# A change to a kernel

A Trainium2 kernel in raw Bass. Each change is traced through the code before it is run; then its result is given, and at the end why.

## The inputs

The reference program's inputs, by name, type and shape:

~~~text
x: float32 [128, 128, 256]
adj: int32 [128, 128, 128]
L0_gnn_weight: float32 [3, 256, 256]
L0_gnn_w_ih: float32 [768, 256]
L0_gnn_w_hh: float32 [768, 256]
L0_gnn_b_ih: float32 [768]
L0_gnn_b_hh: float32 [768]
L1_gnn_W: float32 [256, 256]
L1_gnn_a: float32 [1, 512]
~~~

## The kernel

This version passes the check below. Parts that the changes do not touch are left out, as marked.

~~~python
from contextlib import ExitStack
import concourse.bass as bass
from concourse import mybir
F32 = mybir.dt.float32
F32R = mybir.dt.float32r
F16 = mybir.dt.float16
I32 = mybir.dt.int32
ALU = mybir.AluOpType
ACT = mybir.ActivationFunctionType
AX_X = mybir.AxisListType.X
P = 128
D = 256
KC = D // P
GROUP = 4
T = GROUP * P
LAYERS = 3
GATES = 3 * KC
ALPHA = 0.2
EPS = 1e-5
MASKED = -1e30
HSCALE = 2048.0
STEPS = ("hn0", "r0", "in0", "z0", "hn1", "r1", "in1", "z1")
SIDE = {
    (0, 0): [("residual", 1, 0, -1)],
    (0, 1): [("first_transpose", 1, 0, 0)],
    (0, 2): [("residual", 1, 1, -1)],
    (0, 3): [("first_transpose", 1, 1, 0)],
    (0, 4): [("att_transpose", 0, 0, -1)],
    (0, 5): [("neighbours", 1, 0, 0, 0)],
    (0, 6): [("neighbours", 1, 0, 1, 0)],
    (0, 7): [("att_transpose", 0, 1, -1), ("norm_att", 1, -1)],
    (1, 0): [("project", 0, 0, -1)],
    (1, 1): [("transpose", 0, 1, 0, 0)],
    (1, 2): [("project", 0, 1, -1)],
    (1, 3): [("project", 0, 2, -1)],
    (1, 4): [("transpose", 0, 1, 1, 0)],
    (1, 5): [("neighbours", 0, 1, 0, 0), ("project", 0, 3, -1)],
    (1, 6): [("neighbours", 0, 1, 1, 0), ("att_transpose", 1, 0, -1)],
    (1, 7): [("att_transpose", 1, 1, -1)],
    (2, 0): [("scores", 0, -1)],
    (2, 1): [("transpose", 1, 1, 0, 0)],
    (2, 2): [("project", 1, 0, -1)],
    (2, 3): [("project", 1, 1, -1)],
    (2, 4): [("transpose", 1, 1, 1, 0)],
    (2, 5): [("neighbours", 1, 1, 0, 0), ("project", 1, 2, -1)],
    (2, 6): [("neighbours", 1, 1, 1, 0), ("project", 1, 3, -1)],
    (2, 7): [("probs_transpose", 0, -1)],
    (3, 0): [("attend", 0, 0, -1)],
    (3, 1): [("transpose", 0, 2, 0, 0)],
    (3, 2): [("attend", 0, 1, -1)],
    (3, 3): [("scores", 1, -1)],
    (3, 4): [("transpose", 0, 2, 1, 0)],
    (3, 5): [("neighbours", 0, 2, 0, 0)],
    (3, 6): [("neighbours", 0, 2, 1, 0)],
    (3, 7): [("probs_transpose", 1, -1)],
    (4, 0): [("attend", 1, 0, -1)],
    (4, 1): [("transpose", 1, 2, 0, 0)],
    (4, 2): [("attend", 1, 1, -1)],
    (4, 3): [("norm_gnn", 0, 1)],
    (4, 4): [("transpose", 1, 2, 1, 0)],
    (4, 5): [("neighbours", 1, 2, 0, 0)],
    (4, 6): [("neighbours", 1, 2, 1, 0)],
    (5, 0): [("residual", 0, 0, 0)],
    (5, 1): [("first_transpose", 0, 0, 1)],
    (5, 2): [("residual", 0, 1, 0)],
    (5, 3): [("first_transpose", 0, 1, 1)],
    (5, 4): [("norm_att", 0, 0)],
    (5, 5): [("neighbours", 0, 0, 0, 1)],
    (5, 6): [("neighbours", 0, 0, 1, 1)],
    (5, 7): [("norm_gnn", 1, 1)],
}
PROLOGUE = [("norm_gnn", 0, 0), ("first_transpose", 0, 0, 0), ("first_transpose", 0, 1, 0),
            ("neighbours", 0, 0, 0, 0), ("neighbours", 0, 0, 1, 0), ("norm_gnn", 1, 0)]
def per_group(p, a):
    return p * 2 + a + 1
def per_chunk(p, a, c):
    return p * 4 + 2 * a + c + 1
def per_graph(p, a, b):
    return p * 8 + 4 * a + b + 1
def per_gate(p, a, layer, c):
    return p * 12 + 4 * layer + 2 * a + c + 1
def per_later_layer(p, a, layer, c):
    return p * 8 + 4 * (layer - 1) + 2 * a + c + 1
def per_load(p):
    return p * 16 + 16
def wait_reached(engine, semaphore, count):
    if not (isinstance(count, int) and count < 1):
        engine.wait_ge(semaphore, count)
def graph_blocks(nc, x, adj, weight, w_ih, w_hh, b_ih, b_hh, att_w, att_a, out):
# ... lines 90 to 93 left out
    with ctx:
        def sb(name, shape, dtype):
            return ctx.enter_context(nc.sbuf_tensor(name, shape, dtype))
        def sem(name):
            return ctx.enter_context(nc.semaphore(name))
# ... lines 99 to 111 left out
        with ExitStack() as setup:
            def tmp(name, shape, dtype=F32):
                return setup.enter_context(nc.sbuf_tensor(name, shape, dtype))
# ... lines 115 to 121 left out
            banks = [setup.enter_context(nc.psum_tensor(f"setup_bank{i}", [P, 512], F32)) for i in range(4)]
            loaded = setup.enter_context(nc.semaphore("loaded"))
            ident_ready = setup.enter_context(nc.semaphore("ident_ready"))
            bank_full = setup.enter_context(nc.semaphore("bank_full"))
            hi_ready = setup.enter_context(nc.semaphore("hi_ready"))
            bank_read = setup.enter_context(nc.semaphore("bank_read"))
            bias_step = setup.enter_context(nc.semaphore("bias_step"))
            LOADS = 7
# ... lines 130 to 135 left out
            COLS = (slice(0, 2 * D), slice(2 * D, 3 * D))
            HALF = (slice(0, 3 * P), slice(3 * P, 6 * P))
            with nc.Block() as block:
                @block.sync
                def _(sp):
                    sp.dma_start(raw_ih[:], w_ih.rearrange("(c p) e -> p c e", p=P)).then_inc(loaded, 16)
                    sp.dma_start(raw_w[:], weight.rearrange("l (c p) e -> p l c e", p=P)).then_inc(loaded, 16)
                    sp.dma_start(raw_hh[:], w_hh.rearrange("(c p) e -> p c e", p=P)).then_inc(loaded, 16)
                    sp.dma_start(raw_att[:], att_w.rearrange("(c p) f -> p c f", p=P)).then_inc(loaded, 16)
                    with nc.allow_non_contiguous_dma(reason="small vectors, once"):
                        sp.dma_start(att_col[:], att_a.rearrange("o (w k p) -> p (o w) k", w=2, p=P)).then_inc(loaded, 16)
                        sp.dma_start(bih[:], b_ih.rearrange("(c p) -> p c", p=P)).then_inc(loaded, 16)
                        sp.dma_start(bhh[:], b_hh.rearrange("(c p) -> p c", p=P)).then_inc(loaded, 16)
                @block.gpsimd
                def _(pool):
                    nc.gpsimd.memset(ident[:], 0.0).then_inc(ident_ready, 1)
                    nc.gpsimd.memset(quarter, 0.25)
                    nc.gpsimd.memset(per_d, 1.0 / D)
                    nc.gpsimd.memset(eps, EPS)
                    nc.gpsimd.memset(minus_half, -0.5)
                    pool.wait_ge(ident_ready, 1)
                    nc.gpsimd.affine_select(out=ident[:], in_=ident[:], compare_op=ALU.not_equal, fill=1.0, base=0,
                                            pattern=[[-1, P]], channel_multiplier=1).then_inc(ident_ready, 1)
# ... lines 159 to 202 left out
                def _(act):
                    for n, fill in enumerate(fills):
                        if fill[0] in ("ih", "w"):
                            continue
                        hi, _, scale = split_target(*fill)
                        act.wait_ge(bank_full, n + 1)
                        nc.scalar.activation(hi, banks[n % 4][:, 0:hi.shape[-1]], ACT.Copy,
                                             scale=scale).then_inc(hi_ready, 1)
                @block.vector
                def _(dve):
                    for n, (what, where, which) in enumerate(fills):
                        dve.wait_ge(bank_full, n + 1)
                        bank = banks[n % 4]
                        if what == "ih":
                            nc.vector.tensor_copy(ih_t[:, where, HALF[which]], bank[:, 0:3 * P]).then_inc(bank_read, 1)
                        elif what == "w":
                            nc.vector.tensor_copy(w_t[:, where, which, :], bank[:, 0:D]).then_inc(bank_read, 1)
                        else:
                            hi, lo, scale = split_target(what, where, which)
                            dve.wait_ge(hi_ready, n - plain + 1)
                            nc.vector.scalar_tensor_tensor(lo, bank[:, 0:lo.shape[-1]], scale, hi.bitcast(F32),
                                                           ALU.mult, ALU.subtract).then_inc(bank_read, 1)
                    nc.vector.tensor_tensor(b_rz[:], bih[:, 0:4], bhh[:, 0:4], ALU.add).then_inc(bias_step, 1)
                    dve.wait_ge(bias_step, 1)
                    nc.vector.tensor_scalar(b_rz[:], b_rz[:], 0.5, None, ALU.mult)
                    nc.vector.tensor_scalar(b_hn[:], bhh[:, 4:6], 0.5, None, ALU.mult)
        def both(name, shape, dtype):
            return [sb(f"{name}{a}", shape, dtype) for a in range(2)]
# ... lines 231 to 235 left out
        ht = both("ht", [P, KC, T], F32)
        ht_hi = [both(f"ht_hi{q}_", [P, KC, T], F32R) for q in range(2)]
        ht_lo = [both(f"ht_lo{q}_", [P, KC, T], F32R) for q in range(2)]
# ... lines 239 to 264 left out
        KINDS = ("gnn", "att")
# ... lines 266 to 268 left out
        def bank(name):
            return ctx.enter_context(nc.psum_tensor(name, [P, 512], F32))
# ... lines 271 to 285 left out
        ht_hi_ready, first_ht_hi_ready = sem("ht_hi_ready"), sem("first_ht_hi_ready")
# ... lines 287 to 291 left out
        rn_ready, n_pre_ready, diff_ready, zdiff_ready, h_ready = (sem("rn_ready"), sem("n_pre_ready"),
                                                                   sem("diff_ready"), sem("zdiff_ready"),
                                                                   sem("h_ready"))
        ht_lo_ready, first_ht_lo_ready = sem("ht_lo_ready"), sem("first_ht_lo_ready")
# ... lines 296 to 304 left out
        LN_STEPS = 10
# ... lines 306 to 309 left out
        def dram_group(view, index):
            return view[bass.ds(index, 1)].rearrange("n t b d -> (n t) b d")
        def exists(p):
            return not isinstance(p, int) or 0 <= p < pairs
        def slots(p, gate, side):
            for slot in range(2 * LAYERS):
                for step in range(len(STEPS)):
                    if exists(p):
                        gate(p, slot % 2, slot // 2, STEPS[step][:-1], step // 4)
                    for stage, *which, offset in SIDE.get((slot, step), ()):
                        if exists(p + offset) and (exists(p) or offset < 0):
                            side[stage](p + offset, *which)
        def all_pairs(engine, gate, side):
            for stage, *which, _ in PROLOGUE:
                side[stage](0, *which)
            slots(0, gate, side)
            with engine.Fori(1, pairs - 1) as p:
                slots(p, gate, side)
            slots(pairs - 1, gate, side)
            slots(pairs, gate, side)
        with nc.Block() as block:
            @block.sync
            def _(sp):
                def load_gnn(p, a):
                    index = sp.snap(p * 2 + a)
                    wait_reached(sp, relu_gnn_ready, per_group(p - 1, a))
                    sp.dma_start(x_in[a][:], dram_group(x_v, index)).then_inc(x_in_loaded[a], 16)
                    wait_reached(sp, adj_s_ready, per_group(p - 1, a))
                    sp.dma_start(adj_in[a][:], dram_group(adj_v, index)).then_inc(adj_in_loaded[a], 16)
                def store(p, a):
                    index = sp.snap(p * 2 + a)
                    sp.wait_ge(out_ready, per_chunk(p, a, 1))
                    sp.dma_start(dram_group(out_v, index), x_res[a][:]).then_inc(out_stored[a], 16)
                def load_att(p, a):
                    index = sp.snap(p * 2 + a)
                    wait_reached(sp, out_stored[a], per_load(p - 1))
                    sp.dma_start(x_res[a][:], dram_group(x_v, index)).then_inc(x_res_loaded[a], 16)
                    wait_reached(sp, mask_ready, per_group(p - 1, a))
                    sp.dma_start(adj_att[a][:], dram_group(adj_v, index)).then_inc(adj_att_loaded[a], 16)
                def pair(p):
                    for a in range(2):
                        if exists(p + 1):
                            load_gnn(p + 1, a)
                    for a in range(2):
                        if exists(p - 1):
                            store(p - 1, a)
                        load_att(p, a)
                load_gnn(0, 0)
                load_gnn(0, 1)
                pair(0)
                with sp.Fori(1, pairs - 1) as p:
                    pair(p)
                pair(pairs - 1)
                for a in range(2):
                    store(pairs - 1, a)
                for a in range(2):
                    sp.wait_ge(out_stored[a], per_load(pairs - 1))
            @block.tensor
            def _(pe):
# ... lines 369 to 373 left out
                def gate(p, a, layer, name, c):
                    n = per_gate(p, a, layer, c)
                    row = {"hn": 4, "r": 0, "in": 4, "z": 2}[name] + c
                    cols = slice(row * P, (row + 1) * P)
                    from_h = [(wh_hi[:, k, cols], wh_lo[:, k, cols], ht_hi[layer % 2][a][:, k, :],
                               ht_lo[layer % 2][a][:, k, :]) for k in range(KC)]
                    from_nb = [(wi_hi[:, layer, k, cols], wi_lo[:, layer, k, cols], nb_hi[a][:, k, :],
                                nb_lo[a][:, k, :]) for k in range(KC)]
                    if name == "hn":
                        if c == 0 and layer == 0:
                            pe.wait_ge(first_ht_lo_ready, per_chunk(p, a, 1))
                        elif c == 0:
                            pe.wait_ge(ht_lo_ready, per_later_layer(p, a, layer, 1))
                        wait_reached(pe, hn_ready, n - 1)
                        products(hn_bank[:], from_h).then_inc(hn_done, 1)
                    elif name == "r":
                        wait_reached(pe, tanh_r_ready, n - 1)
                        if c == 0:
                            pe.wait_ge(nb_lo_ready, per_gate(p, a, layer, 1))
                        products(r_bank[:], from_h + from_nb).then_inc(r_done, 1)
                    elif name == "in":
                        wait_reached(pe, n_pre_ready, n - 1)
                        products(in_bank[:], from_nb).then_inc(in_done, 1)
                    else:
                        wait_reached(pe, tanh_z_ready, n - 1)
                        products(z_bank[:], from_h + from_nb).then_inc(z_done, 1)
# ... lines 400 to 403 left out
                def columns_of(source, b):
                    return source[:, b * P:(b + 1) * P]
                def first_transpose(p, a, c):
                    pe.wait_ge(relu_gnn_ready, per_group(p, a))
                    wait_reached(pe, first_ht_lo_ready, per_chunk(p, a, c) - 1)
                    wait_reached(pe, x1_ready, per_chunk(p - 1, a, c))
                    group_transposes(relu_gnn, lambda s, b: s[:, b, c * P:(c + 1) * P]).then_inc(first_t_done, 1)
                def transpose(p, a, layer, c):
                    pe.wait_ge(h_ready, per_gate(p, a, layer - 1, c))
                    wait_reached(pe, h_lo_ready, per_later_layer(p, a, layer, c) - 1)
                    if layer == 1 and a == 0 and c == 0:
                        pe.wait_ge(first_ht_lo_ready, per_chunk(p, 1, 1))
                    if layer == 1 and c == 0:
                        wait_reached(pe, ut_lo_ready, per_chunk(p - 1, a, 1))
                    group_transposes(ht[a][:, c, :], columns_of).then_inc(t_done, 1)
                def residual(p, a, c):
                    pe.wait_ge(h_ready, per_gate(p, a, LAYERS - 1, c))
                    wait_reached(pe, x1_ready, per_chunk(p, a, c) - 1)
                    if a == 0 and c == 0:
                        pe.wait_ge(h_lo_ready, per_later_layer(p, 1, 2, 1))
                    if exists(p + 1) and (a, c) != (0, 0):
                        before = (0, 0) if a == 0 else ((0, 1) if c == 0 else (1, 0))
                        pe.wait_ge(first_ht_lo_ready, per_chunk(p + 1, *before))
                    group_transposes(ht[a][:, c, :], columns_of).then_inc(res_t_done, 1)
                def att_transpose(p, a, c):
                    pe.wait_ge(relu_att_ready, per_group(p, a))
                    wait_reached(pe, ut_lo_ready, per_chunk(p, a, c) - 1)
# ... lines 431 to 434 left out
                    if a == 1 and c == 0 and exists(p + 1):
                        pe.wait_ge(h_lo_ready, per_later_layer(p + 1, 0, 1, 1))
                    group_transposes(relu_att, lambda s, b: s[:, b, c * P:(c + 1) * P]).then_inc(att_t_done, 1)
                def neighbours(p, a, layer, c):
                    n = per_gate(p, a, layer, c)
                    if layer == 0:
                        pe.wait_ge(first_h_lo_ready, per_group(p, a))
                        pe.wait_ge(adj_s_ready, per_group(p, a))
                    else:
                        pe.wait_ge(h_lo_ready, per_later_layer(p, a, layer, c))
                    wait_reached(pe, nb_lo_ready, n - 1)
                    for b in range(GROUP):
# ... lines 447 to 450 left out
                    last.then_inc(nb_done, 1)
                def project(p, a, b):
                    pe.wait_ge(ut_lo_ready, per_chunk(p, a, 1))
                    wait_reached(pe, wh_lo_ready, per_graph(p, a, b) - 1)
                    if a == 0 and b == 0:
                        wait_reached(pe, out_ready, per_chunk(p - 1, 1, 1))
                    nodes = slice(b * P, (b + 1) * P)
                    products(w_bank[:, 0:D + 2],
                             [(ut_hi[:, k, nodes], ut_lo[:, k, nodes], wa_hi[:, k, :], wa_lo[:, k, :])
                              for k in range(KC)]).then_inc(wh_done, 1)
                def scores(p, a):
                    pe.wait_ge(wh_lo_ready, per_graph(p, a, GROUP - 1))
                    wait_reached(pe, pt_lo_ready, per_group(p, a) - 1)
                    for b in range(GROUP):
                        last = nc.tensor.transpose(s_bank[:, b * P:(b + 1) * P],
                                                   s12[a][:, b, 1:2].broadcast_to([P, P]), ident[:])
                    last.then_inc(s2_done, 1)
                def probs_transpose(p, a):
                    pe.wait_ge(prob_ready, per_group(p, a))
                    for b in range(GROUP):
                        last = nc.tensor.transpose(s_bank[:, b * P:(b + 1) * P], prob[:, b, :], ident[:])
                    last.then_inc(probs_t_done, 1)
                def attend(p, a, half):
                    pe.wait_ge(pt_lo_ready, per_group(p, a))
                    wait_reached(pe, out_ready, per_chunk(p, a, half) - 1)
                    if a == 0 and half == 0:
                        pe.wait_ge(wh_lo_ready, per_graph(p, 1, GROUP - 1))
                    for i in range(2):
                        b = 2 * half + i
                        last = products(w_bank[:, i * D:(i + 1) * D],
                                        [(pt_hi[:, b, :], pt_lo[:, b, :], wh_out_hi[a][:, b, :], wh_out_lo[a][:, b, :])])
                    last.then_inc(attend_done, 1)
                all_pairs(pe, gate, {
                    "norm_gnn": lambda p, a: None, "norm_att": lambda p, a: None,
                    "first_transpose": first_transpose, "transpose": transpose, "residual": residual,
                    "att_transpose": att_transpose, "neighbours": neighbours, "project": project, "scores": scores,
                    "probs_transpose": probs_transpose, "attend": attend})
            @block.scalar
            def _(act):
                def gate(p, a, layer, name, c):
                    n = per_gate(p, a, layer, c)
                    if name == "hn":
                        act.wait_ge(hn_done, n)
                        wait_reached(act, rn_ready, n - 2)
                        nc.scalar.activation(hn_b[c][:], hn_bank[:], ACT.Identity,
                                             bias=b_hn[:, c:c + 1]).then_inc(hn_ready, 1)
                        if c == 1:
                            new_h_hi(p, a, layer, 0)
                    elif name == "r":
                        act.wait_ge(r_done, n)
                        wait_reached(act, rn_ready, n - 2)
                        nc.scalar.activation(tanh_r[c][:], r_bank[:], ACT.Tanh, bias=b_rz[:, c:c + 1],
                                             scale=0.5).then_inc(tanh_r_ready, 1)
                    elif name == "in":
                        act.wait_ge(n_pre_ready, n)
                        wait_reached(act, h_ready, n - 2)
                        nc.scalar.activation(n_out[c][:], n_pre[c][:], ACT.Tanh,
                                             bias=bih[:, 4 + c:5 + c]).then_inc(n_ready, 1)
                    else:
                        act.wait_ge(z_done, n)
                        wait_reached(act, zdiff_ready, n - 2)
                        nc.scalar.activation(tanh_z[c][:], z_bank[:], ACT.Tanh, bias=b_rz[:, 2 + c:3 + c],
                                             scale=0.5).then_inc(tanh_z_ready, 1)
                        if c == 1:
                            new_h_hi(p, a, layer, 1)
                def new_h_hi(p, a, layer, c):
                    if layer < LAYERS - 1:
                        act.wait_ge(h_ready, per_gate(p, a, layer, c))
                        nc.scalar.activation(ht_hi[(layer + 1) % 2][a][:, c, :], ht[a][:, c, :],
                                             ACT.Copy).then_inc(ht_hi_ready, 1)
                def norm(kind, source, target, ready):
                    rstd, shift = ln[kind][7], ln[kind][9]
                    for b in range(GROUP):
                        last = nc.scalar.activation(target[:, b, :], source[:, b, :], ACT.Relu,
                                                    bias=shift[:, b:b + 1], scale=rstd[:, b:b + 1])
                    last.then_inc(ready, 1)
                def norm_gnn(p, a):
                    wait_reached(act, first_t_done, per_chunk(p, a, 0) - 1)
                    wait_reached(act, first_h_lo_ready, per_group(p, a) - 1)
                    act.wait_ge(ln_step["gnn"], per_group(p, a) * LN_STEPS)
                    norm("gnn", x_in[a], relu_gnn, relu_gnn_ready)
                    wait_reached(act, nb_done, per_gate(p - 1, a, 2, 1))
                    act.wait_ge(relu_gnn_ready, per_group(p, a))
                    for c in range(KC):
                        last = nc.scalar.activation(h_hi[a][:, c], relu_gnn[:, :, c * P:(c + 1) * P], ACT.Copy,
                                                    scale=HSCALE)
                    last.then_inc(first_h_hi_ready, 1)
                def norm_att(p, a):
                    wait_reached(act, att_t_done, per_chunk(p, a, 0) - 1)
                    act.wait_ge(ln_step["att"], per_group(p, a) * LN_STEPS)
                    norm("att", x_res[a], relu_att, relu_att_ready)
                def first_transpose(p, a, c):
                    act.wait_ge(first_t_done, per_chunk(p, a, c))
                    nc.scalar.activation(ht[a][:, c, :], t_bank[:], ACT.Copy)
                    nc.scalar.activation(ht_hi[0][a][:, c, :], t_bank[:], ACT.Copy).then_inc(first_ht_hi_ready, 1)
                def transpose(p, a, layer, c):
                    act.wait_ge(t_done, per_later_layer(p, a, layer, c))
                    nc.scalar.activation(h_hi[a][:, c].rearrange("p b t -> p (b t)"), t_bank[:], ACT.Copy,
                                         scale=HSCALE).then_inc(h_hi_ready, 1)
                def neighbours(p, a, layer, c):
                    act.wait_ge(nb_done, per_gate(p, a, layer, c))
                    nc.scalar.activation(nb_hi[a][:, c, :], nb_bank[:], ACT.Copy).then_inc(nb_hi_ready, 1)
                def att_transpose(p, a, c):
                    act.wait_ge(att_t_done, per_chunk(p, a, c))
                    wait_reached(act, wh_done, per_graph(p, a, 0) - 1)
                    nc.scalar.activation(ut_hi[:, c, :], t_bank[:], ACT.Copy).then_inc(ut_hi_ready, 1)
                def project(p, a, b):
                    act.wait_ge(wh_done, per_graph(p, a, b))
                    nc.scalar.activation(wh_out_hi[a][:, b, :], w_bank[:, 0:D], ACT.Copy).then_inc(wh_hi_ready, 1)
                def scores(p, a):
                    act.wait_ge(minus_max_ready, per_group(p, a))
                    wait_reached(act, probs_t_done, per_group(p, a) - 1)
                    for b in range(GROUP):
                        last = nc.scalar.activation(prob[:, b, :], score[:, b, :], ACT.Exp,
                                                    bias=minus_max[:, b:b + 1], accum_out=row_sum[:, b:b + 1])
                    last.then_inc(prob_ready, 1)
                def probs_transpose(p, a):
                    act.wait_ge(probs_t_done, per_group(p, a))
                    nc.scalar.activation(pt_hi[:].rearrange("p b t -> p (b t)"), s_bank[:],
                                         ACT.Copy).then_inc(pt_hi_ready, 1)
                all_pairs(act, gate, {
                    "norm_gnn": norm_gnn, "norm_att": norm_att, "first_transpose": first_transpose,
                    "transpose": transpose, "residual": lambda p, a, c: None, "att_transpose": att_transpose,
                    "neighbours": neighbours, "project": project, "scores": scores,
                    "probs_transpose": probs_transpose, "attend": lambda p, a, half: None})
            @block.vector
            def _(dve):
                def low_part(lo, whole, hi, ready):
                    nc.vector.tensor_tensor(lo, whole, hi.bitcast(F32), ALU.subtract).then_inc(ready, 1)
                def gate(p, a, layer, name, c):
                    n = per_gate(p, a, layer, c)
                    if name == "r":
                        dve.wait_ge(hn_ready, n)
                        dve.wait_ge(tanh_r_ready, n)
                        wait_reached(dve, n_ready, n - 2)
                        nc.vector.scalar_tensor_tensor(n_pre[c][:], tanh_r[c][:], 1.0, hn_b[c][:], ALU.add,
                                                       ALU.mult).then_inc(rn_ready, 1)
                    elif name == "in":
                        dve.wait_ge(rn_ready, n)
                        dve.wait_ge(in_done, n)
                        nc.vector.tensor_tensor(n_pre[c][:], n_pre[c][:], in_bank[:], ALU.add).then_inc(n_pre_ready, 1)
                    elif name == "z":
                        dve.wait_ge(n_ready, n)
                        wait_reached(dve, h_ready, n - 2)
                        nc.vector.tensor_tensor(diff[c][:], ht[a][:, c, :], n_out[c][:],
                                                ALU.subtract).then_inc(diff_ready, 1)
                        dve.wait_ge(diff_ready, n)
                        dve.wait_ge(tanh_z_ready, n)
                        nc.vector.scalar_tensor_tensor(diff[c][:], tanh_z[c][:], 1.0, diff[c][:], ALU.add,
                                                       ALU.mult).then_inc(zdiff_ready, 1)
                        dve.wait_ge(zdiff_ready, n)
                        nc.vector.scalar_tensor_tensor(ht[a][:, c, :], diff[c][:], 0.5, n_out[c][:], ALU.mult,
                                                       ALU.add).then_inc(h_ready, 1)
                        if c == 1:
                            new_h_lo(p, a, layer, 1)
                    elif name == "hn" and c == 1:
                        new_h_lo(p, a, layer, 0)
                def new_h_lo(p, a, layer, c):
                    if layer < LAYERS - 1:
                        q = (layer + 1) % 2
                        dve.wait_ge(ht_hi_ready, per_later_layer(p, a, layer + 1, c))
                        low_part(ht_lo[q][a][:, c, :], ht[a][:, c, :], ht_hi[q][a][:, c, :], ht_lo_ready)
                def statistics(kind, source):
                    for b in range(GROUP):
                        last = nc.vector.bn_stats(stats[kind][:, b, :], source[:, b, :])
                    last.then_inc(stats_ready[kind], 1)
                def norm_gnn(p, a):
                    dve.wait_ge(x_in_loaded[a], per_load(p))
                    wait_reached(dve, ln_step["gnn"], (per_group(p, a) - 1) * LN_STEPS)
                    statistics("gnn", x_in[a])
                    dve.wait_ge(adj_in_loaded[a], per_load(p))
                    wait_reached(dve, nb_done, per_gate(p - 1, a, 2, 1))
                    nc.vector.tensor_scalar(adj_s[a][:], adj_in[a][:], 0.0, 1.0 / HSCALE, ALU.not_equal,
                                            ALU.mult).then_inc(adj_s_ready, 1)
                    dve.wait_ge(first_h_hi_ready, per_group(p, a))
                    for c in range(KC):
                        last = nc.vector.scalar_tensor_tensor(h_lo[a][:, c], relu_gnn[:, :, c * P:(c + 1) * P], HSCALE,
                                                              h_hi[a][:, c], ALU.mult, ALU.subtract)
                    last.then_inc(first_h_lo_ready, 1)
                def norm_att(p, a):
                    dve.wait_ge(x1_ready, per_chunk(p, a, 1))
                    wait_reached(dve, ln_step["att"], (per_group(p, a) - 1) * LN_STEPS)
                    statistics("att", x_res[a])
                def first_transpose(p, a, c):
                    dve.wait_ge(first_ht_hi_ready, per_chunk(p, a, c))
                    low_part(ht_lo[0][a][:, c, :], t_bank[:], ht_hi[0][a][:, c, :], first_ht_lo_ready)
                def transpose(p, a, layer, c):
                    dve.wait_ge(h_hi_ready, per_later_layer(p, a, layer, c))
                    nc.vector.scalar_tensor_tensor(h_lo[a][:, c].rearrange("p b t -> p (b t)"), t_bank[:], HSCALE,
                                                   h_hi[a][:, c].rearrange("p b t -> p (b t)"), ALU.mult,
                                                   ALU.subtract).then_inc(h_lo_ready, 1)
                def residual(p, a, c):
                    dve.wait_ge(x_res_loaded[a], per_load(p))
                    dve.wait_ge(res_t_done, per_chunk(p, a, c))
                    part = x_res[a][:, :, c * P:(c + 1) * P]
                    nc.vector.tensor_tensor(part, part, t_bank[:].rearrange("p (b t) -> p b t", b=GROUP),
                                            ALU.add).then_inc(x1_ready, 1)
                def neighbours(p, a, layer, c):
                    dve.wait_ge(nb_hi_ready, per_gate(p, a, layer, c))
                    low_part(nb_lo[a][:, c, :], nb_bank[:], nb_hi[a][:, c, :], nb_lo_ready)
                def att_transpose(p, a, c):
                    dve.wait_ge(ut_hi_ready, per_chunk(p, a, c))
                    low_part(ut_lo[:, c, :], t_bank[:], ut_hi[:, c, :], ut_lo_ready)
                def project(p, a, b):
                    dve.wait_ge(wh_hi_ready, per_graph(p, a, b))
                    nc.vector.tensor_copy(s12[a][:, b, :], w_bank[:, D:D + 2])
                    low_part(wh_out_lo[a][:, b, :], w_bank[:, 0:D], wh_out_hi[a][:, b, :], wh_lo_ready)
                def scores(p, a):
                    n = per_group(p, a)
                    dve.wait_ge(adj_att_loaded[a], per_load(p))
                    wait_reached(dve, probs_t_done, n - 1)
                    nc.vector.tensor_scalar(prob[:], adj_att[a][:], 0.0, MASKED, ALU.is_equal,
                                            ALU.mult).then_inc(mask_ready, 1)
                    dve.wait_ge(s2_done, n)
                    wait_reached(dve, prob_ready, n - 1)
                    nc.vector.tensor_tensor(score[:], s_bank[:].rearrange("p (b t) -> p b t", b=GROUP),
                                            s12[a][:, :, 0:1].broadcast_to([P, GROUP, P]),
                                            ALU.add).then_inc(sum_ready, 1)
                    dve.wait_ge(sum_ready, n)
                    nc.vector.scalar_tensor_tensor(score[:], score[:], ALPHA, score[:], ALU.mult,
                                                   ALU.max).then_inc(leaky_ready, 1)
                    dve.wait_ge(leaky_ready, n)
                    dve.wait_ge(mask_ready, n)
                    nc.vector.tensor_tensor(score[:], score[:], prob[:], ALU.add).then_inc(masked_ready, 1)
                    dve.wait_ge(masked_ready, n)
                    nc.vector.tensor_reduce(row_max[:], score[:], AX_X, ALU.max).then_inc(max_ready, 1)
                    dve.wait_ge(max_ready, n)
                    nc.vector.tensor_scalar(minus_max[:], row_max[:], -1.0, None, ALU.mult).then_inc(minus_max_ready, 1)
                def probs_transpose(p, a):
                    n = per_group(p, a)
                    dve.wait_ge(prob_ready, n)
# ... lines 682 to 686 left out
                    low_part(pt_lo[:].rearrange("p b t -> p (b t)"), s_bank[:],
                             pt_hi[:].rearrange("p b t -> p (b t)"), pt_lo_ready)
                def attend(p, a, half):
                    dve.wait_ge(attend_done, per_chunk(p, a, half))
                    dve.wait_ge(row_scale_ready, per_group(p, a))
                    for i in range(2):
                        b = 2 * half + i
                        last = nc.vector.scalar_tensor_tensor(x_res[a][:, b, :], w_bank[:, i * D:(i + 1) * D],
                                                              row_scale[a][:, b:b + 1], x_res[a][:, b, :], ALU.mult,
                                                              ALU.add)
                    last.then_inc(out_ready, 1)
                all_pairs(dve, gate, {
                    "norm_gnn": norm_gnn, "norm_att": norm_att, "first_transpose": first_transpose,
                    "transpose": transpose, "residual": residual, "att_transpose": att_transpose,
                    "neighbours": neighbours, "project": project, "scores": scores,
                    "probs_transpose": probs_transpose, "attend": attend})
            @block.gpsimd
            def _(pool):
                def norm(kind, p, a, last_read, last_count):
                    base = (per_group(p, a) - 1) * LN_STEPS
                    st = stats[kind]
                    total, gap, m2, gap2, gap2_4, m2_d, var, rstd, scaled, shift, var_eps = ln[kind]
                    step = ln_step[kind]
                    pool.wait_ge(stats_ready[kind], per_group(p, a))
                    wait_reached(pool, last_read, last_count)
                    nc.gpsimd.tensor_tensor(total, st[:, :, 1], st[:, :, 4], ALU.add).then_inc(step, 1)
                    nc.gpsimd.tensor_tensor(gap, st[:, :, 1], st[:, :, 4], ALU.subtract).then_inc(step, 1)
                    nc.gpsimd.tensor_tensor(m2, st[:, :, 2], st[:, :, 5], ALU.add).then_inc(step, 1)
                    pool.wait_ge(step, base + 2)
                    nc.gpsimd.tensor_tensor(scaled, total, minus_half, ALU.mult)
                    nc.gpsimd.tensor_tensor(gap2, gap, gap, ALU.mult).then_inc(step, 1)
                    pool.wait_ge(step, base + 3)
                    nc.gpsimd.tensor_tensor(m2_d, m2, per_d, ALU.mult).then_inc(step, 1)
                    pool.wait_ge(step, base + 4)
                    nc.gpsimd.tensor_tensor(gap2_4, gap2, quarter, ALU.mult).then_inc(step, 1)
                    pool.wait_ge(step, base + 6)
                    nc.gpsimd.tensor_tensor(var, gap2_4, m2_d, ALU.add).then_inc(step, 1)
                    pool.wait_ge(step, base + 7)
                    nc.gpsimd.tensor_tensor(var_eps, var, eps, ALU.add).then_inc(step, 1)
                    pool.wait_ge(step, base + 8)
                    nc.gpsimd.tensor_tensor(rstd, var_eps, minus_half, ALU.pow).then_inc(step, 1)
                    pool.wait_ge(step, base + 9)
                    nc.gpsimd.tensor_tensor(shift, scaled, rstd, ALU.mult).then_inc(step, 1)
                def norm_gnn(p, a):
                    norm("gnn", p, a, relu_gnn_ready, per_group(p, a) - 1)
                def norm_att(p, a):
                    norm("att", p, a, relu_att_ready, per_group(p, a) - 1)
                def skip(*which):
                    return None
                all_pairs(pool, skip, {
                    "norm_gnn": norm_gnn, "norm_att": norm_att, "first_transpose": skip, "transpose": skip,
                    "residual": skip, "att_transpose": skip, "neighbours": skip, "project": skip, "scores": skip,
                    "probs_transpose": skip, "attend": skip})
_INS = ["x", "adj", "L0_gnn_weight", "L0_gnn_w_ih", "L0_gnn_w_hh", "L0_gnn_b_ih", "L0_gnn_b_hh", "L1_gnn_W",
        "L1_gnn_a"]
def kernel(**inputs):
    import numpy as _np
    import concourse.bacc as _bacc
    from concourse import mybir as _mybir
    from concourse.bass_utils import run_bass_kernel_spmd as _run
    nc = _bacc.Bacc("TRN2", target_bir_lowering=False, num_devices=1)
    arrays, args = {}, []
    for name in _INS:
        a = _np.ascontiguousarray(inputs[name])
        arrays[f"in_{name}_dram"] = a
        args.append(nc.dram_tensor(f"in_{name}_dram", a.shape, _mybir.dt.from_np(a.dtype), kind="ExternalInput").ap())
    out = nc.dram_tensor("out_dram", inputs["x"].shape, _mybir.dt.float32, kind="ExternalOutput").ap()
    graph_blocks(nc, *args, out)
    r = _run(nc, [arrays], core_ids=[0])
    return r.results[0]["out_dram"]
~~~

## The check

Each version is built for the chip and then run in the instruction-level simulator with its race detector on. The run must end, and the outputs must be finite and agree with the reference within bounds. A version can fail by a data race, a semaphore race, a deadlock, NaN or inf, wrong values, a read of memory that it has not written, or a refusal by the build. The simulator fills memory that was never written with NaN and refuses most reads of bytes that still belong to an earlier tile. The race detector takes semaphore waits and drains, with what follows from them, as order. Queue order serves between TensorE's matmuls and transposes, except in the row-tile case below; on another engine it does not order a compute instruction's write after an earlier compute instruction's read, whatever the distance. It also counts as data races, when nothing orders them, two engines on one PSUM bank and 32-partition quadrant, reads included; two matmuls from different row tiles of one tiling mode into one bank and quadrant; and two Pool instructions in which different Q7 cores both read or both write the same 16 partitions, the cores being counted from each operand's start partition. A wait on an engine's compute instruction covers its earlier compute instructions. Most reads of SBUF or PSUM bytes last written under another tensor's name are refused, padding included.

## Change 1, to the kernel above

~~~diff
--- before.py
+++ after.py
@@ -25,52 +25,50 @@
     (0, 1): [("first_transpose", 1, 0, 0)],
     (0, 2): [("residual", 1, 1, -1)],
     (0, 3): [("first_transpose", 1, 1, 0)],
-    (0, 4): [("att_transpose", 0, 0, -1)],
-    (0, 5): [("neighbours", 1, 0, 0, 0)],
-    (0, 6): [("neighbours", 1, 0, 1, 0)],
-    (0, 7): [("att_transpose", 0, 1, -1), ("norm_att", 1, -1)],
-    (1, 0): [("project", 0, 0, -1)],
-    (1, 1): [("transpose", 0, 1, 0, 0)],
-    (1, 2): [("project", 0, 1, -1)],
-    (1, 3): [("project", 0, 2, -1)],
-    (1, 4): [("transpose", 0, 1, 1, 0)],
-    (1, 5): [("neighbours", 0, 1, 0, 0), ("project", 0, 3, -1)],
-    (1, 6): [("neighbours", 0, 1, 1, 0), ("att_transpose", 1, 0, -1)],
+    (0, 4): [("neighbours", 1, 0, 0, 0)],
+    (0, 5): [("neighbours", 1, 0, 1, 0), ("att_transpose", 0, 0, -1)],
+    (0, 6): [("stats_att", 1, -1)],
+    (0, 7): [("att_transpose", 0, 1, -1)],
+    (1, 0): [("transpose", 0, 1, 0, 0), ("apply_att", 1, -1)],
+    (1, 1): [("project", 0, 0, -1), ("split_state", 0, 1, 0, 0)],
+    (1, 2): [("transpose", 0, 1, 1, 0)],
+    (1, 3): [("neighbours", 0, 1, 0, 0), ("project", 0, 1, -1)],
+    (1, 4): [("split_state", 0, 1, 1, 0), ("project", 0, 2, -1)],
+    (1, 5): [("neighbours", 0, 1, 1, 0), ("project", 0, 3, -1)],
+    (1, 6): [("att_transpose", 1, 0, -1)],
     (1, 7): [("att_transpose", 1, 1, -1)],
-    (2, 0): [("scores", 0, -1)],
-    (2, 1): [("transpose", 1, 1, 0, 0)],
-    (2, 2): [("project", 1, 0, -1)],
-    (2, 3): [("project", 1, 1, -1)],
-    (2, 4): [("transpose", 1, 1, 1, 0)],
-    (2, 5): [("neighbours", 1, 1, 0, 0), ("project", 1, 2, -1)],
-    (2, 6): [("neighbours", 1, 1, 1, 0), ("project", 1, 3, -1)],
-    (2, 7): [("probs_transpose", 0, -1)],
-    (3, 0): [("attend", 0, 0, -1)],
-    (3, 1): [("transpose", 0, 2, 0, 0)],
-    (3, 2): [("attend", 0, 1, -1)],
-    (3, 3): [("scores", 1, -1)],
-    (3, 4): [("transpose", 0, 2, 1, 0)],
-    (3, 5): [("neighbours", 0, 2, 0, 0)],
-    (3, 6): [("neighbours", 0, 2, 1, 0)],
-    (3, 7): [("probs_transpose", 1, -1)],
-    (4, 0): [("attend", 1, 0, -1)],
-    (4, 1): [("transpose", 1, 2, 0, 0)],
-    (4, 2): [("attend", 1, 1, -1)],
-    (4, 3): [("norm_gnn", 0, 1)],
-    (4, 4): [("transpose", 1, 2, 1, 0)],
-    (4, 5): [("neighbours", 1, 2, 0, 0)],
-    (4, 6): [("neighbours", 1, 2, 1, 0)],
+    (2, 0): [("transpose", 1, 1, 0, 0), ("scores", 0, -1)],
+    (2, 1): [("split_state", 1, 1, 0, 0), ("project", 1, 0, -1)],
+    (2, 2): [("transpose", 1, 1, 1, 0), ("softmax", 0, -1)],
+    (2, 3): [("neighbours", 1, 1, 0, 0), ("project", 1, 1, -1)],
+    (2, 4): [("split_state", 1, 1, 1, 0), ("probs_transpose", 0, -1)],
+    (2, 5): [("neighbours", 1, 1, 1, 0), ("project", 1, 2, -1)],
+    (2, 6): [("project", 1, 3, -1)],
+    (3, 0): [("transpose", 0, 2, 0, 0), ("scores", 1, -1)],
+    (3, 1): [("split_state", 0, 2, 0, 0), ("attend", 0, 0, -1)],
+    (3, 2): [("transpose", 0, 2, 1, 0), ("softmax", 1, -1)],
+    (3, 3): [("neighbours", 0, 2, 0, 0), ("attend", 0, 1, -1)],
+    (3, 4): [("split_state", 0, 2, 1, 0), ("probs_transpose", 1, -1)],
+    (3, 5): [("neighbours", 0, 2, 1, 0)],
+    (4, 0): [("transpose", 1, 2, 0, 0)],
+    (4, 1): [("split_state", 1, 2, 0, 0), ("attend", 1, 0, -1)],
+    (4, 2): [("transpose", 1, 2, 1, 0), ("stats_gnn", 0, 1)],
+    (4, 3): [("neighbours", 1, 2, 0, 0), ("attend", 1, 1, -1)],
+    (4, 4): [("split_state", 1, 2, 1, 0)],
+    (4, 5): [("neighbours", 1, 2, 1, 0), ("apply_gnn", 0, 1)],
+    (4, 7): [("split_gnn", 0, 1)],
     (5, 0): [("residual", 0, 0, 0)],
     (5, 1): [("first_transpose", 0, 0, 1)],
-    (5, 2): [("residual", 0, 1, 0)],
+    (5, 2): [("residual", 0, 1, 0), ("stats_gnn", 1, 1)],
     (5, 3): [("first_transpose", 0, 1, 1)],
-    (5, 4): [("norm_att", 0, 0)],
-    (5, 5): [("neighbours", 0, 0, 0, 1)],
-    (5, 6): [("neighbours", 0, 0, 1, 1)],
-    (5, 7): [("norm_gnn", 1, 1)],
+    (5, 4): [("neighbours", 0, 0, 0, 1), ("stats_att", 0, 0)],
+    (5, 5): [("neighbours", 0, 0, 1, 1), ("apply_gnn", 1, 1)],
+    (5, 6): [("split_gnn", 1, 1)],
+    (5, 7): [("apply_att", 0, 0)],
 }
-PROLOGUE = [("norm_gnn", 0, 0), ("first_transpose", 0, 0, 0), ("first_transpose", 0, 1, 0),
-            ("neighbours", 0, 0, 0, 0), ("neighbours", 0, 0, 1, 0), ("norm_gnn", 1, 0)]
+PROLOGUE = [("stats_gnn", 0, 0), ("apply_gnn", 0, 0), ("split_gnn", 0, 0), ("first_transpose", 0, 0, 0),
+            ("first_transpose", 0, 1, 0), ("stats_gnn", 1, 0), ("neighbours", 0, 0, 0, 0), ("neighbours", 0, 0, 1, 0),
+            ("apply_gnn", 1, 0), ("split_gnn", 1, 0)]
 def per_group(p, a):
     return p * 2 + a + 1
 def per_chunk(p, a, c):
@@ -317,11 +315,12 @@
                     if exists(p):
                         gate(p, slot % 2, slot // 2, STEPS[step][:-1], step // 4)
                     for stage, *which, offset in SIDE.get((slot, step), ()):
-                        if exists(p + offset) and (exists(p) or offset < 0):
+                        if stage in side and exists(p + offset) and (exists(p) or offset < 0):
                             side[stage](p + offset, *which)
         def all_pairs(engine, gate, side):
             for stage, *which, _ in PROLOGUE:
-                side[stage](0, *which)
+                if stage in side:
+                    side[stage](0, *which)
             slots(0, gate, side)
             with engine.Fori(1, pairs - 1) as p:
                 slots(p, gate, side)
@@ -481,7 +480,6 @@
                                         [(pt_hi[:, b, :], pt_lo[:, b, :], wh_out_hi[a][:, b, :], wh_out_lo[a][:, b, :])])
                     last.then_inc(attend_done, 1)
                 all_pairs(pe, gate, {
-                    "norm_gnn": lambda p, a: None, "norm_att": lambda p, a: None,
                     "first_transpose": first_transpose, "transpose": transpose, "residual": residual,
                     "att_transpose": att_transpose, "neighbours": neighbours, "project": project, "scores": scores,
                     "probs_transpose": probs_transpose, "attend": attend})
@@ -494,8 +492,6 @@
                         wait_reached(act, rn_ready, n - 2)
                         nc.scalar.activation(hn_b[c][:], hn_bank[:], ACT.Identity,
                                              bias=b_hn[:, c:c + 1]).then_inc(hn_ready, 1)
-                        if c == 1:
-                            new_h_hi(p, a, layer, 0)
                     elif name == "r":
                         act.wait_ge(r_done, n)
                         wait_reached(act, rn_ready, n - 2)
@@ -511,20 +507,17 @@
                         wait_reached(act, zdiff_ready, n - 2)
                         nc.scalar.activation(tanh_z[c][:], z_bank[:], ACT.Tanh, bias=b_rz[:, 2 + c:3 + c],
                                              scale=0.5).then_inc(tanh_z_ready, 1)
-                        if c == 1:
-                            new_h_hi(p, a, layer, 1)
-                def new_h_hi(p, a, layer, c):
-                    if layer < LAYERS - 1:
-                        act.wait_ge(h_ready, per_gate(p, a, layer, c))
-                        nc.scalar.activation(ht_hi[(layer + 1) % 2][a][:, c, :], ht[a][:, c, :],
-                                             ACT.Copy).then_inc(ht_hi_ready, 1)
+                def split_state(p, a, layer, c):
+                    act.wait_ge(h_ready, per_gate(p, a, layer - 1, c))
+                    nc.scalar.activation(ht_hi[layer % 2][a][:, c, :], ht[a][:, c, :],
+                                         ACT.Copy).then_inc(ht_hi_ready, 1)
                 def norm(kind, source, target, ready):
                     rstd, shift = ln[kind][7], ln[kind][9]
                     for b in range(GROUP):
                         last = nc.scalar.activation(target[:, b, :], source[:, b, :], ACT.Relu,
                                                     bias=shift[:, b:b + 1], scale=rstd[:, b:b + 1])
                     last.then_inc(ready, 1)
-                def norm_gnn(p, a):
+                def apply_gnn(p, a):
                     wait_reached(act, first_t_done, per_chunk(p, a, 0) - 1)
                     wait_reached(act, first_h_lo_ready, per_group(p, a) - 1)
                     act.wait_ge(ln_step["gnn"], per_group(p, a) * LN_STEPS)
@@ -535,7 +528,7 @@
                         last = nc.scalar.activation(h_hi[a][:, c], relu_gnn[:, :, c * P:(c + 1) * P], ACT.Copy,
                                                     scale=HSCALE)
                     last.then_inc(first_h_hi_ready, 1)
-                def norm_att(p, a):
+                def apply_att(p, a):
                     wait_reached(act, att_t_done, per_chunk(p, a, 0) - 1)
                     act.wait_ge(ln_step["att"], per_group(p, a) * LN_STEPS)
                     norm("att", x_res[a], relu_att, relu_att_ready)
@@ -557,7 +550,7 @@
                 def project(p, a, b):
                     act.wait_ge(wh_done, per_graph(p, a, b))
                     nc.scalar.activation(wh_out_hi[a][:, b, :], w_bank[:, 0:D], ACT.Copy).then_inc(wh_hi_ready, 1)
-                def scores(p, a):
+                def softmax(p, a):
                     act.wait_ge(minus_max_ready, per_group(p, a))
                     wait_reached(act, probs_t_done, per_group(p, a) - 1)
                     for b in range(GROUP):
@@ -569,10 +562,10 @@
                     nc.scalar.activation(pt_hi[:].rearrange("p b t -> p (b t)"), s_bank[:],
                                          ACT.Copy).then_inc(pt_hi_ready, 1)
                 all_pairs(act, gate, {
-                    "norm_gnn": norm_gnn, "norm_att": norm_att, "first_transpose": first_transpose,
-                    "transpose": transpose, "residual": lambda p, a, c: None, "att_transpose": att_transpose,
-                    "neighbours": neighbours, "project": project, "scores": scores,
-                    "probs_transpose": probs_transpose, "attend": lambda p, a, half: None})
+                    "apply_gnn": apply_gnn, "apply_att": apply_att, "split_state": split_state,
+                    "first_transpose": first_transpose, "transpose": transpose, "att_transpose": att_transpose,
+                    "neighbours": neighbours, "project": project, "softmax": softmax,
+                    "probs_transpose": probs_transpose})
             @block.vector
             def _(dve):
                 def low_part(lo, whole, hi, ready):
@@ -601,20 +594,15 @@
                         dve.wait_ge(zdiff_ready, n)
                         nc.vector.scalar_tensor_tensor(ht[a][:, c, :], diff[c][:], 0.5, n_out[c][:], ALU.mult,
                                                        ALU.add).then_inc(h_ready, 1)
-                        if c == 1:
-                            new_h_lo(p, a, layer, 1)
-                    elif name == "hn" and c == 1:
-                        new_h_lo(p, a, layer, 0)
-                def new_h_lo(p, a, layer, c):
-                    if layer < LAYERS - 1:
-                        q = (layer + 1) % 2
-                        dve.wait_ge(ht_hi_ready, per_later_layer(p, a, layer + 1, c))
-                        low_part(ht_lo[q][a][:, c, :], ht[a][:, c, :], ht_hi[q][a][:, c, :], ht_lo_ready)
+                def split_state(p, a, layer, c):
+                    q = layer % 2
+                    dve.wait_ge(ht_hi_ready, per_later_layer(p, a, layer, c))
+                    low_part(ht_lo[q][a][:, c, :], ht[a][:, c, :], ht_hi[q][a][:, c, :], ht_lo_ready)
                 def statistics(kind, source):
                     for b in range(GROUP):
                         last = nc.vector.bn_stats(stats[kind][:, b, :], source[:, b, :])
                     last.then_inc(stats_ready[kind], 1)
-                def norm_gnn(p, a):
+                def stats_gnn(p, a):
                     dve.wait_ge(x_in_loaded[a], per_load(p))
                     wait_reached(dve, ln_step["gnn"], (per_group(p, a) - 1) * LN_STEPS)
                     statistics("gnn", x_in[a])
@@ -622,12 +610,13 @@
                     wait_reached(dve, nb_done, per_gate(p - 1, a, 2, 1))
                     nc.vector.tensor_scalar(adj_s[a][:], adj_in[a][:], 0.0, 1.0 / HSCALE, ALU.not_equal,
                                             ALU.mult).then_inc(adj_s_ready, 1)
+                def split_gnn(p, a):
                     dve.wait_ge(first_h_hi_ready, per_group(p, a))
                     for c in range(KC):
                         last = nc.vector.scalar_tensor_tensor(h_lo[a][:, c], relu_gnn[:, :, c * P:(c + 1) * P], HSCALE,
                                                               h_hi[a][:, c], ALU.mult, ALU.subtract)
                     last.then_inc(first_h_lo_ready, 1)
-                def norm_att(p, a):
+                def stats_att(p, a):
                     dve.wait_ge(x1_ready, per_chunk(p, a, 1))
                     wait_reached(dve, ln_step["att"], (per_group(p, a) - 1) * LN_STEPS)
                     statistics("att", x_res[a])
@@ -696,7 +685,8 @@
                                                               ALU.add)
                     last.then_inc(out_ready, 1)
                 all_pairs(dve, gate, {
-                    "norm_gnn": norm_gnn, "norm_att": norm_att, "first_transpose": first_transpose,
+                    "stats_gnn": stats_gnn, "split_gnn": split_gnn, "stats_att": stats_att,
+                    "split_state": split_state, "first_transpose": first_transpose,
                     "transpose": transpose, "residual": residual, "att_transpose": att_transpose,
                     "neighbours": neighbours, "project": project, "scores": scores,
                     "probs_transpose": probs_transpose, "attend": attend})
@@ -727,16 +717,11 @@
                     nc.gpsimd.tensor_tensor(rstd, var_eps, minus_half, ALU.pow).then_inc(step, 1)
                     pool.wait_ge(step, base + 9)
                     nc.gpsimd.tensor_tensor(shift, scaled, rstd, ALU.mult).then_inc(step, 1)
-                def norm_gnn(p, a):
+                def stats_gnn(p, a):
                     norm("gnn", p, a, relu_gnn_ready, per_group(p, a) - 1)
-                def norm_att(p, a):
+                def stats_att(p, a):
                     norm("att", p, a, relu_att_ready, per_group(p, a) - 1)
-                def skip(*which):
-                    return None
-                all_pairs(pool, skip, {
-                    "norm_gnn": norm_gnn, "norm_att": norm_att, "first_transpose": skip, "transpose": skip,
-                    "residual": skip, "att_transpose": skip, "neighbours": skip, "project": skip, "scores": skip,
-                    "probs_transpose": skip, "attend": skip})
+                all_pairs(pool, lambda *step: None, {"stats_gnn": stats_gnn, "stats_att": stats_att})
 _INS = ["x", "adj", "L0_gnn_weight", "L0_gnn_w_ih", "L0_gnn_w_hh", "L0_gnn_b_ih", "L0_gnn_b_hh", "L1_gnn_W",
         "L1_gnn_a"]
 def kernel(**inputs):
~~~

### Trace

1. Hunks in order, without judgement.
- SIDE and PROLOGUE: the `norm_*` stages become `stats_*`, `apply_*` and `split_gnn`. `split_state` and `softmax` are new stages. Transposes, neighbours, projects, scores, probabilities and attends move (t_bank, w_bank, s_bank, nb_bank).
- `slots` and `all_pairs`: a stage runs only `if stage in side`.
- PE: two no-op names are dropped.
- ACT: `new_h_hi` leaves the gates and becomes `split_state` (ht, ht_hi, ht_hi_ready). `norm_*` become `apply_*`; `scores` becomes `softmax`.
- DVE: `new_h_lo` becomes `split_state` (ht_lo, ht_lo_ready). `norm_gnn` is cut into `stats_gnn` and `split_gnn`.
- Pool: norms run at the `stats_*` entries.

2. Parsing and names. `for stage, *which, _ in PROLOGUE` gives ("stats_gnn", 1, 0) which=[1] and p=0. ACT's dictionary has no "scores", "residual" or "attend", and each was absent or a no-op for ACT except scores, now "softmax". DVE has no "apply_*" or "softmax". Pool's gate `lambda *step: None` takes the five arguments. Every stage that does work on an engine is in that engine's dictionary. No new buffer, operand shape or PSUM tensor appears, so no operand rule or space sum changes.

3. Does t_bank keep its user order, on which the PE waits rest? New order: residual(1,0,-1) at (0,0), first(1,0) at (0,1), residual(1,1,-1), first(1,1), att(0,0) at (0,5), att(0,1) at (0,7), transpose(0,1,0) at (1,0), transpose(0,1,1) at (1,2), att(1,0) at (1,6), att(1,1) at (1,7), then transposes for (1,1), (0,2), (1,2), then residual(0,0) at (5,0), first, residual, first. This is the old sequence. For transpose(0,1,0), `pe.wait_ge(first_ht_lo_ready, per_chunk(p, 1, 1))` and `ut_lo_ready` of (p-1,0,1) cover both predecessors. Part of `att_transpose` is left out; its predecessors are unchanged.

4. Other banks. w_bank: project 0 b=0..3 in slot 1, project 1 at (2,1), (2,3), (2,5), (2,6), attend 0 at (3,1), (3,3), attend 1 at (4,1), (4,3). Same order, and attend(0,0) waits `wh_lo_ready` for graph (1,3), produced at (2,6). s_bank: scores 0 (2,0), probabilities 0 (2,4), scores 1 (3,0), probabilities 1 (3,4). scores 1 waits `pt_lo_ready` at per_group-1. nb_bank: per_gate order is kept, with `nb_lo_ready` n-1 each time.

5. pt_hi is single. Does probs_transpose(1) at (3,4) overwrite it under attend(0,1)? attend(0,1) is at (3,3), earlier on PE. ACT's write waits `probs_t_done`. The Trainium skill says matmuls complete in program order, so the attend has finished. attend(1,1) at (4,3) likewise precedes the next pair's probabilities.

6. split_state counts. per_later_layer at p=0: (0,1): 1,2 at (1,1),(1,4); (1,1): 3,4 at (2,1),(2,4); (0,2): 5,6 at (3,1),(3,4); (1,2): 7,8 at (4,1),(4,4). Both ACT and DVE run them in that order. PE's hn waits 2 at (2,0), 4 at (3,0), 6 at (4,0), 8 at (5,0): each producer is earlier in the schedule. ACT's `h_ready` target for (0,1,0) is per_gate(0,0,0,0)=1, from z0 at (0,3); for (1,2,1) it is 8, from z1 in slot 3.

7. Can z of the next layer overwrite ht while split_state still reads it? For (0, layer 1), DVE writes ht after `tanh_z_ready`, behind PE's z, behind hn, which waited `ht_lo_ready` per_later_layer(p,0,1,1). low_part had waited `ht_hi_ready`, covering ACT's read. PE transposes sit before hn. Both chunks are closed by that wait.

8. ht_hi and ht_lo reuse. split_state(0,2) writes slot 0, last read by PE in slot 0's gates. ACT waits h_ready of layer 1, which follows that layer's PE products and hence the earlier ones. first_transpose(0,0,+1) at (5,1) writes the same buffer after slot 4's gates, through `first_t_done`. For a=1 the same holds between slots 5 and (0,1).

9. h_hi and nb buffers. Is chunk 1 replaced too early, now that transpose(…,1) precedes neighbours(…,0)? The old layer's neighbours are earlier on PE: (0,4),(0,5) for a=1 layer 0 against (2,0),(2,2). neighbours(c) waits `h_lo_ready` for its own c. Part of `neighbours` is left out. r waits nb_lo: (1,5) before (2,1), (2,5) before (3,1), (3,5) before (4,1), (4,5) before (5,1), (5,5) before the next (0,1), (0,5) before (1,1).

10. GNN norm, middle pair p preparing p+1. stats(0) at (4,2) waits x_in and nb_done of (p,0,2,1), issued at (3,5). Pool follows. apply(0) at (4,5) waits `ln_step`; split at (4,7). neighbours(0,0,·,+1) at (5,4) needs first_h_lo from (4,7) and adj_s from (4,2). stats(1) at (5,2) waits nb_done of (p,1,2,1), at (4,5). apply(1) at (5,5) waits first transposes at (5,1),(5,3) and `first_h_lo_ready` from (4,7), so shared relu_gnn is free on PE, DVE and ACT. split(1) at (5,6) precedes neighbours(1,0,0,0) at the next (0,4). Pool's stats(1) waits relu_gnn_ready from apply(0), so ln scratch is protected.

11. split_gnn lost its neighbouring adj waits. Is h_lo still safe? It waits `first_h_hi_ready`; ACT waited `nb_done` before writing h_hi, so the old PE reads of h_lo are covered too.

12. Attention norm and softmax. stats_att(0,0) at (5,4) follows residuals (5,0),(5,2); apply at (5,7); att_transpose at the next (0,5). stats_att(1,-1) at (0,6), apply at (1,0) waits att(0,0),(0,1) done, both earlier; att(1,0) at (1,6). ut_hi for a=1 waits `wh_done` for all four project 0, the last at (1,5). softmax(0) at (2,2) waits minus_max from DVE scores at (2,0); mask 1 at (3,0) waits `probs_t_done` from (2,4).

13. Sync circularity and ends. pair(p) loads gnn(p+1) after relu_gnn_ready of p, given at (4,5) and (5,5) of p-1. store(p-1,0) waits (3,3) of p, then load_att(p,0) needs mask_ready from (2,0), before residual at (5,0). store(p-1,1) waits (4,3), before residual at the next (0,0). Prologue: stats(1,0) precedes neighbours; its nb_done target is negative and skipped. Epilogue `slots(pairs)` runs only offset -1 stages, stats_att(1,-1) at (0,6) and apply at (1,0) among them. No engine meets a wait whose producer stands behind it.

14. Forecast: nothing traced leaves an access unordered, a count short or a cycle. Each semaphore keeps its one incrementing engine. The riskiest new access is split_state's later read of ht, closed by hn's `pe.wait_ge(ht_lo_ready, per_later_layer(p, a, layer, 1))`. A pass is expected.

Verdict before the run: it passes the check (chance of passing: 91 in 100).

### Result

The version passed the check.

## Why change 1 passed

A near version deadlocked:

~~~text
DeadlockException: Deadlock detected!
simulate(): machine quiescent with 42 timeline(s) still parked — deadlock:
  core 0 I-1535: parked on SemWait { wait: SyncWait { sync_type: semaphore, id: 159, ant_name: Some("wh_lo_ready"), wait_mode: sem_ge_reg, wait_value: None, wait_reg: Some("PE_tmp_1532") }, receive_overhead_ns: 29 }
  core 0 I-1553: pa
~~~

From that version to this one:

~~~diff
--- before.py
+++ after.py
@@ -34,7 +34,7 @@
     (1, 2): [("transpose", 0, 1, 1, 0)],
     (1, 3): [("neighbours", 0, 1, 0, 0), ("project", 0, 1, -1)],
-    (1, 4): [("split_state", 0, 1, 1, 0), ("att_transpose", 1, 0, -1)],
-    (1, 5): [("neighbours", 0, 1, 1, 0), ("project", 0, 2, -1)],
-    (1, 6): [("project", 0, 3, -1)],
+    (1, 4): [("split_state", 0, 1, 1, 0), ("project", 0, 2, -1)],
+    (1, 5): [("neighbours", 0, 1, 1, 0), ("project", 0, 3, -1)],
+    (1, 6): [("att_transpose", 1, 0, -1)],
     (1, 7): [("att_transpose", 1, 1, -1)],
     (2, 0): [("transpose", 1, 1, 0, 0), ("scores", 0, -1)],
~~~

The easiest place to break was the order of `project` and `att_transpose` in the rewritten `SIDE`. ACT's `att_transpose` holds `wait_reached(act, wh_done, per_graph(p, a, 0) - 1)`: for a=1 and pair 0 that is 4, all four projections of group 0. The rule comes from the code: a queue must not wait for something that needs a later entry of the same queue.

Here `("project", 0, 3, -1)` is at (1, 5) and `("att_transpose", 1, 0, -1)` at (1, 6), so all four producers stand ahead of the wait.

The near version put `att_transpose` at (1, 4), ahead of projects 2 and 3. ACT then stops with `wh_done` short of 4. PE can still run project 2, bringing it to 3, because project 1's low part is done. Project 3 on PE waits `wh_lo_ready` at 3, through `wait_reached(pe, wh_lo_ready, per_graph(p, a, b) - 1)`. That count needs DVE's project 2, which needs `wh_hi_ready` from ACT's project 2, queued behind the stopped `att_transpose`. The message shows a park on `wh_lo_ready` with `PE_tmp_1532`; it does not name the stage, but PE's project 3 is the likely one. The swap of these entries is the whole difference.

On a chip. No chip run of this version is shown, and a pass in the simulator leaves that open.

The trace in hindsight. The forecast was right. Step 12 decided it: "ut_hi for a=1 waits `wh_done` for all four project 0, the last at (1,5)", with `att_transpose` at (1,6). Step 13 generalised that to all queues, while step 14 named another access as riskiest.

Step 13 is false in one detail: of stats(1,0) it says "its nb_done target is negative". per_gate(-1, 1, 2, 1) is -12 + 8 + 2 + 1 + 1 = 0. It is still skipped, because `count < 1` holds. Step 9's "now that transpose(…,1) precedes neighbours(…,0)" is also false as a description of the change: the old `SIDE` already had that order, with `transpose` of chunk 1 at (1, 4) and `neighbours` of chunk 0 at (1, 5). The check made there still holds.

Steps 3 and 9 touch `att_transpose` and `neighbours`, which are partly left out; the pass settles for the simulated run that their unseen lines neither race nor hang under the new order.

To carry over. When stages are moved in a schedule shared by several in-order queues, check for each wait that its producers, traced through the other engines, do not need a later entry of the waiting queue; here, that all four `project` entries of group 0 precede `att_transpose` of group 1.
